# A change to a kernel

A Trainium2 kernel in raw Bass for eight cores. Each change is traced through the code before it is run; then its result is given, and at the end why.

## The inputs

The reference program's inputs, by name, type and shape, before any split over the cores:

~~~text
x: float32 [16, 64, 512]
ctx_4096: float32 [16, 64, 512]
mask_1x1xSxS2_bk0: bool [1, 1, 64, 64]
L0_ffn_weight: float32 [512, 512]
L0_ffn_bias: float32 [512]
L0_ffn_centroids: float32 [64, 512]
L0_ffn_assignments: int32 [512]
L1_xattn_Wq: float32 [512, 4096]
L1_xattn_Wk: float32 [512, 1024]
L1_xattn_Wv: float32 [512, 1024]
L1_xattn_Wo: float32 [4096, 512]
L1_xattn_q_norm_w: float32 [128]
L1_xattn_k_norm_w: float32 [128]
L1_ffn_W: float32 [512, 512]
L1_ffn_b: float32 [512]
L1_ffn_A: float32 [64, 512]
L1_ffn_B: float32 [512, 64]
L1_ffn_gate_w: float32 [4, 512]
L1_ffn_gate_b: float32 [4]
L2_xattn_Wq: float32 [512, 4096]
L2_xattn_Wk: float32 [512, 1024]
L2_xattn_Wv: float32 [512, 1024]
L2_xattn_Wo: float32 [4096, 512]
L2_ffn_W_gate: float32 [1376, 512]
L2_ffn_W_up: float32 [1376, 512]
L2_ffn_W_down: float32 [512, 1376]
L3_ffn_gate_w: int32 [512, 1792]
L3_ffn_gate_z: int32 [4, 1792]
L3_ffn_gate_s: float32 [4, 1792]
L3_ffn_up_w: int32 [512, 1792]
L3_ffn_up_z: int32 [4, 1792]
L3_ffn_up_s: float32 [4, 1792]
L3_ffn_down_w: int32 [1792, 512]
L3_ffn_down_z: int32 [14, 512]
L3_ffn_down_s: float32 [14, 512]
~~~

## The kernel

This version passes the check below. Parts that the changes do not touch are left out, as marked.

~~~python
from contextlib import ExitStack
import numpy as np
import concourse.bass as bass
from concourse import mybir
F32 = mybir.dt.float32
F32R = mybir.dt.float32r
BF16 = mybir.dt.bfloat16
I32 = mybir.dt.int32
U8 = mybir.dt.uint8
ALU = mybir.AluOpType
ACT = mybir.ActivationFunctionType
AX = mybir.AxisListType
P = 128
CORES = 8
B, C, N = 16, 64, 512
D = N
KT = D // P
T = B * C
NT = T // P
BATCHES = P // C
NC = 64
HG, HD, GROUPS = 4, 128, 8
FF = 1376
FQ = 1792
QT = FQ // P
UP = 32
RANKS = (0, 8, 16, 32, 64)
MR, RG = RANKS[-1], RANKS[-1] + 4
# ... lines 29 to 45 stand in the diff
        nothing = lambda eng, *more: None
        self.scalar = self.vector = self.gpsimd = self.tensor = self.vector_last = nothing
        self.sync = nothing
        self.beside = lambda eng, g: None
        self.steps_scalar = self.steps_vector = self.steps_tensor = self.steps_gpsimd = lambda eng, *more: {}
        self.scalar_early = self.vector_early = nothing
class Order:
    def __init__(self, eng, sem):
        self.eng, self.sem, self.count = eng, sem, 0
    def link(self, ins):
        ins.then_inc(self.sem, 1)
        self.count += 1
        self.eng.wait_ge(self.sem, self.count)
def run(schedule, parts):
    for step, i in schedule:
        if step in parts:
            parts[step](i)
# ... lines 63 to 67 left out
    for _ in range(3):
# ... lines 69 to 74 left out
def row_statistics(m, ve, order, x):
    order.link(ve.bn_stats(m.stats[:, :], x))
    order.link(ve.bn_aggr(m.mean_var[:, :], m.stats[:, :]))
    order.link(ve.tensor_scalar(m.var[:, :], m.mean_var[:, 1:2], EPS_LN, None, ALU.add))
def row_scales(m, ve, order):
    rsqrt(ve, order, m.rstd[:, :], m.var[:, :], m.bits[:, 0:1], m.half[:, 0:1], m.tmp[:, 0:1])
def scaled_rows(m, ve, dst, x):
    return ve.tensor_scalar(dst, x, m.mean_var[:, 0:1], m.rstd[:, 0:1], ALU.subtract, ALU.mult)
def normalise(m, ve, order, dst, x):
    row_statistics(m, ve, order, x)
    row_scales(m, ve, order)
    return scaled_rows(m, ve, dst, x)
def centre(m, ve, order, dst, x):
    row_statistics(m, ve, order, x)
    return ve.tensor_scalar(dst, x, m.mean_var[:, 0:1], None, ALU.subtract)
def normed(layer):
# ... lines 91 to 169 stand in the diff
        self.scope = ctx
# ... lines 171 to 177 stand in the diff
        self.bits = self.sb("rsqrt_bits", [P, 8], I32)
        self.half, self.tmp = self.sb("rsqrt_half", [P, 8]), self.sb("rsqrt_tmp", [P, 8])
        self.ones_row, self.ones_col = self.sb("ones_row", [1, P]), self.sb("ones_col", [P, 1])
        self.ps = [ctx.enter_context(nc.psum_tensor(f"bank{i}", [P, 512], F32)) for i in range(8)]
# ... lines 182 to 188 stand in the diff
        self.stream = Stream(self)
        self.qn, self.kn = self.sb("q_rows", [P, HG, HD]), self.sb("k_rows", [P, 2, HD])
        self.qT, self.kT = self.sb("qT", [P, BATCHES, HG, C]), self.sb("kT", [P, 2, P])
        self.v = self.sb("v_rows", [P, 2, 2, HD])
        self.prob, self.pT = self.sb("probs", [P, 4, P]), self.sb("probsT", [P, 512])
        self.o = self.sb("heads", [P, HG, BATCHES, C])
        self.group_sems = {h: self.sem(f"group_{h}") for h in (
            "q", "kv", "projected", "v_copied", "q_ready", "k_ready", "q_turned", "k_turned", "qT_copied", "kT_copied",
            "scores", "exp", "rtotal", "probs_gpsimd", "probs_vector", "probs_turned", "probT_copied", "heads", "heads_copied")}
    def sb(self, name, shape, dt=F32):
        return self.scope.enter_context(self.nc.sbuf_tensor(f"sb_{name}", shape, dt))
    def sem(self, name):
        return self.ctx.enter_context(self.nc.semaphore(name))
def turn_tokens(m, pe, layer, bank):
    pe.wait_ge(m.s_xn, normed(layer))
    for k in range(KT):
        last = pe.transpose(m.ps[bank][:, k * P:(k + 1) * P], m.xn[:, k * P:(k + 1) * P], m.ident[:, :])
# ... lines 206 to 216 stand in the diff
def context_and_clusters(m, beside):
    ph = Phase()
    SCALE, THRESHOLD, SHARPNESS = 1.0 / 8.0, 0.01, 10.0
    STEPS = BATCHES * KT
    BUFFERS = 2 * BATCHES
# ... lines 222 to 229 stand in the diff
    prob = [m.qn.rearrange("p h d -> p (h d)"), m.qT.rearrange("p b h r -> p (b h r)"), m.xn]
    pT = [m.prob, m.pT.rearrange("p (k n) -> p k n", k=KT)]
    nb = m.sb("l0_nbias", [P, 3])
    tot, rt = m.sb("l0_total", [P, 2, STEPS]), m.sb("l0_rtotal", [P, STEPS])
# ... lines 234 to 236 left out
    bias = m.sb("c0_bias", [1, D])
    dmx, dtot = m.sb("c0_max", [P, 1]), m.sb("c0_total", [P, 1])
    hits, qsel = m.sb("c0_hits", [P, NC]), m.sb("c0_row_hit", [P, 1])
    owner, ownerf = m.sb("c0_owner", [NC, D], I32), m.sb("c0_owner_f", [NC, D])
    mine, minef = m.sb("c0_partition", [NC, 1], I32), m.sb("c0_partition_f", [NC, 1])
    onehot, need = m.sb("c0_onehot", [NC, D]), m.sb("c0_needed", [NC, 1])
# ... lines 243 to 247 left out
    dense_sb = m.sb("c0_dense", [P, D])
    s_rows = [m.sem(f"l0_rows_loaded_{u}") for u in range(2)]
    s_batch = [m.sem(f"l0_batch_loaded_{u}") for u in range(BUFFERS)]
    s_high, s_low = m.sem("l0_high_parts"), m.sem("l0_low_parts")
    s_iota = m.sem("c0_iota")
    s_xn, s_score, s_nb, s_exp = m.sem("l0_xn"), m.sem("l0_scores"), m.sem("l0_nbias"), m.sem("l0_exp")
    s_turn, s_pT, s_val = m.sem("l0_probT"), [m.sem(f"l0_probT_copied_{u}") for u in range(2)], m.sem("l0_out")
    s_onorm, s_oT = m.sem("l0_out_normed"), m.sem("l0_out_turned")
    s_xn2, s_x2t, s_x2T = m.sem("c0_xn"), m.sem("c0_xn_turned"), m.sem("c0_xT")
    s_dot, s_shift, s_cexp, s_hits = m.sem("c0_dots"), m.sem("c0_shifted"), m.sem("c0_exp"), m.sem("c0_hits")
    s_cnt, s_miss, s_nmiss, s_flag = m.sem("c0_count"), m.sem("c0_missing_ready"), m.sem("c0_missing_sum"), m.sem("c0_flag")
    s_densec = m.sem("c0_dense_copied")
    s_dense, s_chitb, s_col, s_qsel = m.sem("c0_dense"), m.sem("c0_hit_wide"), m.sem("c0_column"), m.sem("c0_row_hit")
# ... lines 261 to 267 stand in the diff
        eng.dma_start(x2[u][:, :], m.d["x2"][n]).then_inc(s_batch[u], 16)
        eng.dma_start(c2[u][:, :], m.d["ctx2"][n]).then_inc(s_batch[u], 16)
    def load_rows(eng, j):
        u = j % 2
        eng.dma_start(ctxT[u][:, :, :], m.d["ctxT"][j].rearrange("p (k t) -> p k t", k=KT)).then_inc(s_rows[u], 16)
        eng.dma_start(x_rows[u][:, :], m.d["x"][j * P:(j + 1) * P, :]).then_inc(s_rows[u], 16)
    def sync(sp):
        load_batch(sp, 0)
        sp.dma_start(m.ident[:, :], m.d["ident"]).then_inc(m.s_ident, 16)
        for n in range(1, BUFFERS):
            load_batch(sp, n)
        load_rows(sp, 0)
        load_rows(sp, 1)
        sp.dma_start(m.ctxT_own[:, :, :], m.d["ctxT"][0].rearrange("p (k t) -> p k t", k=KT)).then_inc(m.s_const, 16)
        sp.dma_start(cen[:, :, :], m.d["c0_centroids"].rearrange("p (k c) -> p k c", k=KT)).then_inc(m.s_const, 16)
        sp.dma_start(bias[:, :], m.d["c0_bias"]).then_inc(m.s_const, 16)
        sp.dma_start(owner[:, :], m.d["c0_owner"].to_broadcast([NC, D])).then_inc(m.s_const, 16)
    ph.sync = sync
# ... lines 286 to 296 left out
    first = [("norm", (0, 1)), ("split", 0), ("norm", (1, BUFFERS)), ("split", 1)]
# ... lines 298 to 303 left out
    def further(eng, parts, j):
        eng.wait_ge(s_flag, j - 1)
# ... lines 306 to 310 left out
    def gpsimd(pool):
        def split(n):
            u, w = n % 2, n % BUFFERS
            pool.wait_ge(s_high, 2 * n + 1)
            pool.tensor_tensor(cs[u][second_half, :], c2[w][second_half, :], cs[u][second_half, :].bitcast(F32), ALU.subtract).then_inc(s_low, 1)
            pool.wait_ge(s_low, 2 * n + 1)
            pool.wait_ge(s_high, 2 * n + 2)
            pool.tensor_tensor(xs[1][u][:, :], x2[w][:, :], xs[0][u][:, :].bitcast(F32), ALU.subtract).then_inc(s_low, 1)
            pool.wait_ge(s_low, 2 * n + 2)
        parts = dict(split=split)
        run(first, parts)
        pool.iota(mine[:, :], [[0, 1]], base=0, channel_multiplier=1).then_inc(s_iota, 1)
        further(pool, parts, 2)
    ph.gpsimd = gpsimd
    def scalar(act):
# ... lines 326 to 329 left out
        def split(n):
# ... lines 331 to 344 left out
        def turn(s):
            if s % 2 == 0:
                act.wait_ge(s_turn, s + 1)
                if s >= 2:
                    act.wait_ge(s_val, s - 1)
                act.activation(pT[0][:, :, :], pT_ps[0][:, :].rearrange("p (k n) -> p k n", k=KT), ACT.Copy).then_inc(s_pT[0], 1)
# ... lines 351 to 364 left out
        parts = dict(load=load, split=split, scores=scores, turn=turn, xturn=xturn, dots=dots, dense=dense)
# ... lines 366 to 368 left out
    ph.scalar = scalar
    def vector(ve, after):
        order = Order(ve, s_order)
# ... lines 372 to 391 left out
        def split(n):
# ... lines 393 to 398 left out
        def turn(s):
            if s % 2 == 1:
                ve.wait_ge(s_turn, s + 1)
                if s >= 2:
                    ve.wait_ge(s_val, s - 1)
                ve.tensor_copy(pT[1][:, :, :], pT_ps[1][:, :].rearrange("p (k n) -> p k n", k=KT)).then_inc(s_pT[1], 1)
# ... lines 405 to 449 left out
        parts = dict(norm=norm, split=split, scores=scores, turn=turn, onorm=onorm, oturn=oturn, scales=scales, rows=rows, dots=dots,
# ... lines 451 to 460 left out
    ph.vector = vector
    def tensor(pe):
# ... lines 463 to 473 left out
        def turn(s):
            pe.wait_ge(s_exp, s + 1)
            if s == 0:
                pe.wait_ge(m.s_ident, 16)
            if s >= 2:
                pe.wait_ge(s_pT[s % 2], s // 2)
            for k in range(KT):
                last = pe.transpose(pT_ps[s % 2][:, k * P:(k + 1) * P], prob[s % SB][:, k * P:(k + 1) * P], m.ident[:, :])
            last.then_inc(s_turn, 1)
        def values(s):
            j, b, r = s // STEPS, s % STEPS // KT, s % KT
            if s % STEPS == 0:
                pe.wait_ge(s_rows[j % 2], 32 * (j // 2 + 1))
                if j:
                    pe.wait_ge(s_onorm, j)
            pe.wait_ge(s_pT[s % 2], s // 2 + 1)
            for k in range(KT):
                last = pe.matmul(o_ps[:, r * P + b * C:r * P + (b + 1) * C], pT[s % 2][:, k, :],
                                 ctxT[j % 2][:, k, b * C:(b + 1) * C], start=(k == 0), stop=(k == KT - 1))
            last.then_inc(s_val, 1)
# ... lines 494 to 525 left out
        parts = dict(scores=scores, turn=turn, values=values, oturn=oturn, xturn=xturn, dots=dots, dense=dense, count=count, check=check)
# ... lines 527 to 532 left out
    ph.tensor = tensor
    return ph
def attention(m, rotary, n, layer, beside):
    ph = Phase()
    G = GROUPS
    KV = 2 * HD
    KEYS = C if rotary else P
# ... lines 540 to 544 left out
    _, kv_ps, qT_ps, kT_ps, s_ps, pT_ps, o_ps, y_ps = m.ps
    q_ps = [y_ps if g == 1 else m.ps[0] for g in range(G)]
    S = lambda h: m.sem(f"{n}_{h}")
# ... lines 548 to 563 left out
    else:
# ... lines 565 to 569 left out
        s_kvT = S("kvT_ready")
    w_d = m.d[f"{n}_w"]
    queries = lambda g: [("q_first", g), ("q", g)]
    schedule = [("kv", 0), *queries(0), ("use_q", 0)] if rotary else [*queries(0), ("use_q", 0), ("kv", 0)]
    schedule += [*queries(1), ("turn_q", 0), ("turn_k", 0), ("use_q", 1), ("scores", 0), ("kv", 1), ("turn_p", 0), ("heads", 0)]
    for g in range(1, G):
        schedule += [("turn_q", g), ("turn_k", g)]
        schedule += [("q_first", g + 1)] if g + 1 < G else []
        schedule += [("scores", g)]
        schedule += [("q", g + 1), ("use_q", g + 1), ("kv", g + 1)] if g + 1 < G else [("project", g - 1)]
        schedule += [("keys_turn", 0)] if g + 1 == G else []
        schedule += [("turn_p", g)]
        schedule += [("keys_exp", 0)] if g + 2 == G else []
# ... lines 583 to 589 stand in the diff
    def stream():
        for step, g in schedule:
            first, last = {"q_first": (0, None), "q": (PIECE, s_q), "kv": (2 * PIECE, s_kv), "project": (3 * PIECE, s_wo)}.get(step, (0, None))
# ... lines 593 to 599 stand in the diff
        if rotary:
            sp.dma_start(cosk[:, :], m.d["cosk"]).then_inc(s_tab, 16)
            sp.dma_start(sink[:, :], m.d["sink"]).then_inc(s_tab, 16)
            for b in range(BATCHES):
                sp.dma_start(mask_in[b * C:(b + 1) * C, :], m.d["mask"]).then_inc(s_tab, 16)
        else:
            sp.dma_start(nw[:, :], m.d[f"{n}_norm_w"]).then_inc(s_tab, 16)
    ph.sync = sync
    def scalar_first(act):
        act.wait_ge(m.s_const, 64)
        for b in range(BATCHES):
            act.activation(kvT[:, :, b, 0, :], m.ctxT_own[:, :, b * C:(b + 1) * C], ACT.Copy).then_inc(s_kvT, 1)
    ph.scalar_first = scalar_first
    def over_total(eng, j):
        return eng.tensor_tensor(prob[:, j, :], prob[:, j, :], rt[:, j].unsqueeze(2).broadcast_to([P, 2, KEYS]), ALU.mult)
    def gpsimd(pool):
        def use_q(g):
            if rotary:
                pool.wait_ge(s_rot, g + 1)
                if g:
                    pool.wait_ge(s_qt, base + g)
                pool.tensor_tensor(qn[:, :, :], qa[:, :, :], qb[:, :, :], ALU.add).then_inc(s_qn, 1)
        def scores(g):
            pool.wait_ge(s_rt, base + g + 1)
            over_total(pool, slice(2, 4)).then_inc(s_pn, 1)
            beside.beside(pool, g)
        run(ph.schedule, dict(use_q=use_q, scores=scores, **beside.steps_gpsimd(pool)))
    ph.gpsimd = gpsimd
    def scalar(act):
        if not rotary:
            act.wait_ge(m.s_xT, turned(layer))
            for b in range(BATCHES):
                act.activation(kvT[:, :, b, 1, :], m.xT[:, :, b * C:(b + 1) * C], ACT.Copy).then_inc(s_kvT, 1)
        def use_q(g):
            if not rotary:
# ... lines 635 to 637 left out
                act.activation(sq[:, 0:HG, :], q_ps[g][:, :].rearrange("p (h d) -> p h d", h=HG), ACT.Square).then_inc(s_sq, 1)
        def kv(g):
# ... lines 640 to 642 left out
            else:
                src = kv_ps[:, :].rearrange("p (b w) -> p b w", b=2)
# ... lines 645 to 672 left out
        def turn_p(g):
            cols = 4 * KEYS
# ... lines 675 to 678 left out
        run(ph.schedule, dict(use_q=use_q, kv=kv, turn_q=turn_q, turn_k=turn_k, scores=scores, turn_p=turn_p, **beside.steps_scalar(act)))
        keep_turned(m, act, layer + 1, 0)
    ph.scalar = scalar
# ... lines 682 to 690 left out
    ph.vector_early = vector_early
    def vector(ve, order):
# ... lines 693 to 701 left out
        low, high = slice(0, half), slice(half, HD)
        def use_q(g):
            if rotary:
                src = q_ps[g][:, :].rearrange("p (h d) -> p h d", h=HG)
# ... lines 706 to 735 left out
        def scores(g):
# ... lines 737 to 739 left out
            if rotary:
                ve.wait_ge(s_th, g + 1)
                ve.tensor_tensor(prob[:, :, :], prob[:, :, :], mask[:, :].unsqueeze(1).broadcast_to([P, 4, KEYS]), ALU.add).then_inc(s_mk, 1)
# ... lines 743 to 751 left out
            over_total(ve, slice(0, 2)).then_inc(s_pv, 1)
        def heads(g):
# ... lines 754 to 756 left out
            src = o_ps[:, :].rearrange("p (b h r) -> p b h r", b=BATCHES, h=HG)
            ve.tensor_copy(o[:, :, :, :].rearrange("p h b r -> p b h r"), src).then_inc(s_oc, 1)
        run(ph.schedule, dict(use_q=use_q, kv=kv, scores=scores, heads=heads, **beside.steps_vector(ve, order)))
        ve.wait_ge(s_wo, base + G)
        order.link(ve.tensor_tensor(m.x_own[:, :], m.x_own[:, :], y_ps[:, :], ALU.add))
        (centre if rotary else normalise)(m, ve, order, m.xn[:, :], m.x_own[:, :]).then_inc(m.s_xn, 1)
        beside.vector_last(ve, order)
# ... lines 764 to 773 stand in the diff
            elif g > 1:
                pe.wait_ge(s_rot if rotary else s_qn, (0 if rotary else base) + g)
            queries_of(g, (0, 1)).then_inc(m.s_half, 1)
        def q(g):
            queries_of(g, (2, 3)).then_inc(s_q, 1)
        def kv(g):
# ... lines 780 to 787 left out
            for b in range(1 if rotary else BATCHES):
                for k in range(KT):
                    rows = m.ctxT_own[:, k, :] if rotary else kvT[:, k, b, :, :].rearrange("p s r -> p (s r)")
# ... lines 791 to 809 left out
        def scores(g):
# ... lines 811 to 814 left out
            for b in range(BATCHES):
                for hp in range(2):
                    at = hp * 2 + b if rotary else b * 2 + hp
# ... lines 818 to 820 left out
        def turn_p(g):
# ... lines 822 to 825 left out
            for j in range(2 if rotary else 4):
                src = prob[:, 2 * j:2 * j + 2, :].rearrange("p b k -> p (b k)") if rotary else prob[:, j, :]
# ... lines 828 to 843 left out
        def project(g):
            pe.wait_ge(s_oc, base + g + 1)
            for h in range(HG):
                if h % 2 == 0:
                    w = m.stream.plain(pe, f"{n}_wo{g}_{h // 2}")
                c = slice(h % 2 * D, (h % 2 + 1) * D)
                last = pe.matmul(y_ps[:, :], o[:, h, :, :].rearrange("p b r -> p (b r)"), w[:, c],
                                 start=(g == 0 and h == 0), stop=(g == G - 1 and h == HG - 1))
                if h == 1:
                    last.then_inc(m.s_half, 1)
            last.then_inc(s_wo, 1)
        run(ph.schedule[1:] if rotary else ph.schedule, dict(q_first=q_first, q=q, kv=kv, turn_q=turn_q, turn_k=turn_k, scores=scores, turn_p=turn_p, heads=heads, project=project, **beside.steps_tensor(pe)))
        turn_tokens(m, pe, layer + 1, 0)
    ph.tensor = tensor
    return ph
def ranked_linear(m, after):
    ph = Phase()
    ag, bb, gb = m.sb("r1_a_gate", [P, KT, RG]), m.sb("r1_b", [MR + 1, D]), m.sb("r1_gate_b", [P, 4])
# ... lines 862 to 864 left out
    hg_ps, y_ps, rT_ps = m.ps[1], m.ps[2], m.ps[3]
    S = lambda h: m.sem(f"r1_{h}")
    s_small, s_init, s_hg, s_nb, s_ex, s_rk, s_rT, s_rc, s_y, s_w = (S(h) for h in (
# ... lines 868 to 874 stand in the diff
        sp.dma_start(bb[:, :], m.d["r1_b"]).then_inc(s_small, 16)
        sp.dma_start(gb[:, :], m.d["r1_gate_b"].to_broadcast([P, 4])).then_inc(s_small, 16)
    ph.sync = sync
    def scalar(act):
# ... lines 879 to 881 left out
        act.activation(rT[0:MR, :], rT_ps[0:MR, 0:P], ACT.Copy).then_inc(s_rc, 1)
        keep_turned(m, act, 4, 5)
    ph.scalar = scalar
    def vector(ve, order):
# ... lines 886 to 905 left out
        ve.wait_ge(s_y, 1)
        order.link(ve.tensor_tensor(m.x_own[:, :], m.x_own[:, :], y_ps[:, :], ALU.add))
        centre(m, ve, order, m.xn[:, :], m.x_own[:, :]).then_inc(m.s_xn, 1)
    ph.vector = vector
    def tensor(pe):
        pe.wait_ge(m.s_xT, turned(3))
# ... lines 912 to 919 left out
        last.then_inc(s_w, 1)
# ... lines 921 to 924 left out
        pe.matmul(y_ps[:, :], rT[:, :], bb[:, :], start=False, stop=True).then_inc(s_y, 1)
        after.tensor(pe, early=True)
        turn_tokens(m, pe, 4, 5)
    ph.tensor = tensor
    return ph
def gated_feedforward(m, beside):
    ph = Phase()
    chunks = [(c, min(512, FF - c)) for c in range(0, FF, 512)]
    blocks = [(i, min(P, FF - i)) for i in range(0, FF, P)]
# ... lines 934 to 944 stand in the diff
        return [f"f2_{step}{c}_{h}" for h in range(2 if step in ("gate", "up") else len(pairs(c)))] if step != "turn" else []
    def stream():
        for step, c in schedule:
            names = pieces(step, c)
            for h, name in enumerate(names):
                ends = {"gate": s_g, "up": s_u, "down": s_y}[step]
                used = (ends, c + 1) if h + 1 == len(names) else next_half(m)
                if step == "down":
# ... lines 953 to 976 stand in the diff
            w = chunks[c][1]
            act.wait_ge(s_g, c + 1)
            if c >= 2:
                act.wait_ge(s_hid, c - 1)
            if c == 0:
                act.wait_ge(s_scales, 1)
# ... lines 983 to 995 stand in the diff
            at, w = chunks[c]
# ... lines 997 to 1049 stand in the diff
    ph = Phase()
    ek, ekT = m.sb("n3_k_exp", [P, D]), m.sb("n3_kT", [P, KT, P])
    HEADS = P // 8
    kvm = m.sb("n3_kv_heads", [P, P + HEADS])
    blocks, eq = m.sb("n3_blocks", [P, P]), m.v.rearrange("p a b d -> p (a b d)")
    mx, nb, tot, rt = (m.sb(f"n3_{h}", [P, 1]) for h in ("max", "nbias", "total", "rtotal"))
    rden, y = m.kn[:, 0, 0:KT * HEADS].rearrange("p (k h) -> p k h", k=KT), m.pT[:, :].rearrange("p (k h e) -> p k h e", k=KT, h=HEADS)
    ctx = m.sb("n3_ctx", [P, D])
    kT_ps, kv_ps, y_ps, yT_ps = m.ps[1], m.ps[2], m.ps[2], m.ps[3:5]
    S = lambda h: m.sem(f"n3_{h}")
    s_in, s_nb, s_ek, s_kt, s_kT, s_kv, s_kvm, s_eq, s_yT, s_yn, s_y = (S(h) for h in (
        "loaded", "nbias", "k_exp", "k_turned", "kT_copied", "kv", "kv_masked", "q_exp", "yT", "y_over_den", "y"))
    def load(sp):
        sp.dma_start(blocks[:, :], m.d["blocks"]).then_inc(s_in, 16)
        sp.dma_start(ctx[:, :], m.d["ctx"]).then_inc(s_in, 16)
    ph.load = load
    def steps_scalar(act):
        def keys_exp(_):
            act.wait_ge(s_nb, 1)
            act.activation(ek[:, :], ctx[:, :], ACT.Exp, bias=nb[:, 0:1], accum_out=tot[:, :]).then_inc(s_ek, 1)
        def keys_turn(_):
            act.wait_ge(s_kt, 1)
            act.activation(ekT[:, :, :], kT_ps[:, :].rearrange("p (k c) -> p k c", k=KT), ACT.Copy).then_inc(s_kT, 1)
        return dict(keys_exp=keys_exp, keys_turn=keys_turn)
    ph.steps_scalar = steps_scalar
    def steps_vector(ve, order):
        def keys(_):
            ve.wait_ge(s_in, 32)
            order.link(ve.tensor_reduce(mx[:, :], ctx[:, :], AX.X, ALU.max))
            ve.tensor_scalar(nb[:, :], mx[:, :], -1.0, None, ALU.mult).then_inc(s_nb, 1)
        return dict(keys=keys)
    ph.steps_vector = steps_vector
    def vector_masked(ve, order):
# ... lines 1083 to 1085 left out
        ve.tensor_copy(kvm[:, P:P + HEADS], blocks[:, :].rearrange("p (h e) -> p h e", h=HEADS)[:, :, 0]).then_inc(s_kvm, 1)
        ve.scalar_tensor_tensor(kvm[:, 0:P], kv_ps[:, 0:P], rt[:, 0:1], blocks[:, :], ALU.mult, ALU.mult).then_inc(s_kvm, 1)
    ph.vector_masked = vector_masked
    def steps_tensor(pe):
# ... lines 1090 to 1094 left out
        def keys_values(_):
# ... lines 1096 to 1099 left out
        return dict(keys_turn=keys_turn, keys_values=keys_values)
    ph.steps_tensor = steps_tensor
# ... lines 1102 to 1104 left out
    ph.scalar = scalar
    def vector(ve, order):
        beside.vector_early(ve)
        for h in range(2):
            ks = slice(2 * h, 2 * h + 2)
            src = yT_ps[h][:, 0:2 * (P + HEADS)].rearrange("p (k n) -> p k n", k=2)
# ... lines 1111 to 1119 left out
    ph.vector = vector
# ... lines 1121 to 1134 left out
    ph.tensor = tensor
    return ph
def quantised_feedforward(m):
    ph = Phase()
# ... lines 1139 to 1141 left out
    xT, rem, out_acc = m.xT, m.qn, m.prob
    xp = [m.sb(f"f3_x_part_{i}", [P, KT, P], BF16) for i in range(PARTS)]
    in_group = m.sb("f3_in_group", [P, QT, UP + KT])
    xs, hs = m.sb("f3_x_sums", [UP + KT, 2, P]), m.sb("f3_hidden_sums", [QT, P])
# ... lines 1146 to 1151 left out
    LAG = 4
    sil = m.sb("f3_silu", [P, 2, P])
    hid, hrem = (m.sb(f"f3_{h}", [P, DEEP, P]) for h in ("hidden", "hidden_rest"))
    hp = [m.sb(f"f3_hidden_part_{i}", [P, DEEP, P], BF16) for i in range(PARTS)]
    scaled = [a.rearrange("p b h r -> p (b h) r").rearrange("p (g x) r -> p g (x r)", g=KT) for a in (m.qT,)] + [m.pT[:, :].rearrange("p (g t) -> p g t", g=KT)]
    g_ps, u_ps, corr_ps, d_ps = m.ps[0:2], m.ps[2:4], m.ps[4], m.ps[5:7]
    misc_ps = m.ps[7]
    S = lambda h: m.sem(f"f3_{h}")
    s_w = [S(f"w_loaded_{i}") for i in range((QT + 3) // 4)]
    s_small, s_sz = S("small_loaded"), S("scale_zero_ready")
    s_parts, s_rem, s_xs, s_xsc = S("x_parts"), S("x_rest"), S("x_sums"), S("x_sums_copied")
    s_g, s_u, s_acc, s_sil, s_hid, s_hp0, s_hp1, s_hp2, s_hrem = (S(h) for h in (
# ... lines 1164 to 1167 left out
    s_d, s_dacc, s_hs, s_hsc, s_y = (S(h) for h in ("down", "down_scaled", "hidden_sums", "hidden_sums_copied", "y"))
# ... lines 1169 to 1171 left out
    ph.clear = clear
# ... lines 1173 to 1175 left out
        for dst, src in ((sgu[:, :, :, :], m.d["f3_scales"].rearrange("p (j t g) -> p j t g", j=2, t=QT)),
                         (sd[:, :, :], m.d["f3_down_scales"].rearrange("p (k g) -> p k g", k=KT)),
                         (sz[gate_rows, :], m.d["f3_gate_scale_rows"]), (sz_z[gate_rows, :], m.d["f3_gate_zero_rows"]),
                         (sz[up_rows, :], m.d["f3_up_scale_rows"]), (sz_z[up_rows, :], m.d["f3_up_zero_rows"]),
                         (in_group[:, :, :], m.d["f3_in_group"].rearrange("p (t g) -> p t g", t=QT)),
                         (szd[:, :], m.d["f3_down_scale_rows"]), (szd_z[:, :], m.d["f3_down_zero_rows"])):
            sp.dma_start(dst, src).then_inc(s_small, 16)
    ph.load = load
    def load_weights(pool, i):
        pool.dma_start(w[:, 2 * i:2 * i + 2, :], m.d["f3_w"][2 * i:2 * i + 2].rearrange("t p n -> p t n")).then_inc(s_w[i // 2], 16)
    ph.load_weights = load_weights
    schedule = []
    schedule = [("zero", 0)]
# ... lines 1189 to 1194 left out
    def gpsimd(pool):
        def gate_up(t):
            u = t % 2
            pool.wait_ge(s_us, t + 1)
            pool.tensor_tensor(scaled[u][:, 0:2, :], scaled[u][:, 0:2, :], scaled[u][:, 2:4, :], ALU.add).then_inc(s_add, 1)
            pool.wait_ge(s_add, 3 * t + 1)
            pool.tensor_tensor(scaled[u][:, 0, :], scaled[u][:, 0, :], scaled[u][:, 1, :], ALU.add).then_inc(s_add, 1)
            pool.wait_ge(s_add, 3 * t + 2)
            pool.tensor_tensor(acc[:, u, 1, :], acc[:, u, 1, :], scaled[u][:, 0, :], ALU.add).then_inc(s_add, 1)
        def hidden(t):
            w = t % DEEP
            pool.wait_ge(s_hp0, t + 1)
            pool.tensor_tensor(hrem[:, w, :], hid[:, w, :], hp[0][:, w, :], ALU.subtract).then_inc(s_hrem, 1)
        def last_parts(t):
            w = t % DEEP
            pool.wait_ge(s_hp1, t + 1)
            pool.tensor_tensor(hp[2][:, w, :], hrem[:, w, :], hp[1][:, w, :], ALU.subtract).then_inc(s_hp2, 1)
        run(schedule, dict(gate_up=gate_up, hidden=hidden, last_parts=last_parts))
    ph.gpsimd = gpsimd
    def scalar(act):
        act.wait_ge(m.s_turned, turned(7))
        src = m.ps[0][:, :].rearrange("p (k t) -> p k t", k=KT)
# ... lines 1217 to 1239 left out
        def hidden(t):
# ... lines 1241 to 1249 left out
        run(schedule, dict(zero=zero, gate_up=gate_up, hidden=hidden, last_parts=last_parts))
        act.wait_ge(s_hs, QT)
        act.activation(hs[:, :], misc_ps[0:QT, P:2 * P], ACT.Copy).then_inc(s_hsc, 1)
    ph.scalar = scalar
    def scale_zeros(ve, i):
        ve.wait_ge(s_small, 144)
        dst, zero = ((sz[0:KT, :], sz_z[0:KT, :]), (sz[UP:UP + KT, :], sz_z[UP:UP + KT, :]), (szd[:, :], szd_z[:, :]))[i]
        ve.scalar_tensor_tensor(dst, zero, -1.0, dst, ALU.mult, ALU.mult).then_inc(s_sz, 1)
    ph.scale_zeros = scale_zeros
    def vector(ve, order):
# ... lines 1260 to 1265 left out
        def gate_up(t):
# ... lines 1267 to 1270 left out
            before = t - LAG
            if before >= 0:
                ve.wait_ge(s_d, before + 1)
            for g in range(KT):
                gate = ve.scalar_tensor_tensor(a, g_ps[u][:, g * P:(g + 1) * P], sgu[:, 0, t, g:g + 1], a, ALU.mult, ALU.add)
# ... lines 1276 to 1280 left out
        def hidden(t):
# ... lines 1282 to 1287 left out
        def add_down(t, k):
            a, ps = out_acc[:, k, :], d_ps[t % 2][:, k * P:(k + 1) * P]
# ... lines 1290 to 1298 left out
        def down(t):
# ... lines 1300 to 1303 left out
        run(schedule, dict(gate_up=gate_up, hidden=hidden, down=down))
        ve.wait_ge(s_y, 1)
        ve.tensor_tensor(m.x_own[:, :], m.x_own[:, :], m.ps[1][:, :], ALU.add).then_inc(m.s_x, 1)
    ph.vector = vector
    def tensor(pe):
# ... lines 1309 to 1334 left out
        def down(t):
# ... lines 1336 to 1346 left out
        run(schedule, dict(zero=zero, gate_up=gate_up, down=down))
# ... lines 1348 to 1353 left out
        last.then_inc(s_y, 1)
    ph.tensor = tensor
    return ph
def build(nc, dram, out):
    with ExitStack() as ctx:
        m = Memory(nc, ctx, dram)
        m.f3_w = m.sb("f3_w", [P, QT, 3 * D], BF16)
        s_stored = m.sem("stored")
        beside, beside_first, beside_latent, beside_gated, beside_linear = (Phase() for _ in range(5))
        rotary = attention(m, True, "a2", 4, beside)
        with ExitStack() as m.scope:
            first, latent, ranked = context_and_clusters(m, beside_first), attention(m, False, "a1", 2, beside_latent), ranked_linear(m, rotary)
        m.scope = ctx
        gated, linear, quantised = gated_feedforward(m, beside_gated), linear_attention(m, beside_linear), quantised_feedforward(m)
        for layer in (first, latent, ranked, rotary, gated):
            layer.stream()
# ... lines 1370 to 1373 left out
        beside_latent.beside, beside_latent.vector_early = beside_gpsimd, rotary.vector_early
        def clear_late(pool, g):
            if g == 0:
                quantised.clear(pool)
        beside.beside = clear_late
        def load_late(sp):
            sp.wait_ge(m.group_sems["q"], GROUPS + 1)
# ... lines 1381 to 1402 stand in the diff
        layers = [first, latent, ranked, rotary, gated, linear, quantised]
        block = ctx.enter_context(nc.Block())
        @block.sync
        def _(sp):
            for layer in layers:
                layer.sync(sp)
            m.stream.load(sp)
            sp.wait_ge(m.s_x, 1)
            sp.dma_start(out, m.x_own[:, :]).then_inc(s_stored, 16)
            sp.wait_ge(s_stored, 16)
        @block.scalar
        def _(act):
# ... lines 1415 to 1417 left out
        def _(ve):
# ... lines 1419 to 1424 left out
        def _(pool):
# ... lines 1426 to 1428 left out
        def _(pe):
# ... lines 1430 to 1432 left out
def lay_out(v):
# ... lines 1434 to 1441 left out
    for name, layer in (("a1", "L1"), ("a2", "L2")):
# ... lines 1443 to 1454 left out
    gate, up, down = a["L2_ffn_W_gate"].T, a["L2_ffn_W_up"].T, a["L2_ffn_W_down"].T
# ... lines 1456 to 1476 left out
    for core in range(CORES):
# ... lines 1478 to 1493 left out
~~~

## The check

Each version is built for the chip and then run in the instruction-level simulator with its race detector on. The run must end, and the outputs must be finite and agree with the reference within bounds. A version can fail by a data race, a semaphore race, a deadlock, NaN or inf, wrong values, a read of memory that it has not written, or a refusal by the build. The simulator fills memory that was never written with NaN and refuses most reads of bytes that still belong to an earlier tile. The race detector takes semaphore waits and drains, with what follows from them, as order. Queue order serves between TensorE's matmuls and transposes, except in the row-tile case below; on another engine it does not order a compute instruction's write after an earlier compute instruction's read, whatever the distance. It also counts as data races, when nothing orders them, two engines on one PSUM bank and 32-partition quadrant, reads included; two matmuls from different row tiles of one tiling mode into one bank and quadrant; and two Pool instructions in which different Q7 cores both read or both write the same 16 partitions, the cores being counted from each operand's start partition. A wait on an engine's compute instruction covers its earlier compute instructions. Most reads of SBUF or PSUM bytes last written under another tensor's name are refused, padding included.

## Change 1, to the kernel above

~~~diff
--- before.py
+++ after.py
@@ -29,17 +29,10 @@
 EPS_LN = 1e-5
 MAGIC = 0x5F3759DF
 PIECE = 2 * D
-RAW, SPLIT = 8, 4
-AHEAD = SPLIT - 1
-def first_products(m, pe, layer, ps, ks, w, width, wait):
-    columns = [slice(i * width, (i + 1) * width) for i in range(len(ks))]
-    for k, c in zip(ks, columns):
-        pe.matmul(ps, m.xh[:, k, :], w[0][:, c], start=(k == 0), stop=False)
-        pe.matmul(ps, m.xh[:, k, :], w[1][:, c], start=False, stop=False)
-    if wait:
-        pe.wait_ge(m.s_xl, low_ready(layer))
-    for k, c in zip(ks, columns):
-        last = pe.matmul(ps, m.xl[:, k, :], w[0][:, c], start=False, stop=(k == KT - 1))
+RAW = 8
+def products(m, pe, ps, ks, w, width):
+    for i, k in enumerate(ks):
+        last = pe.matmul(ps, m.xT[:, k, :], w[:, i * width:(i + 1) * width], start=(k == 0), stop=(k == KT - 1))
     return last
 class Phase:
     def __init__(self):
@@ -91,79 +84,28 @@
     return layer - 1
 def turned(layer):
     return (2, 3, 4, 5, 7).index(layer) + 1
-SPLIT_LAYERS = (5,)
-def low_ready(layer):
-    return SPLIT_LAYERS.index(layer) + 1
 class Piece:
     def __init__(self, rows, cols, src, used):
         self.rows, self.cols, self.src, self.used = slice(0, rows), slice(0, cols), src, used
-        self.k, self.low, self.low_ready = None, {}, {}
 class Stream:
     def __init__(self, m):
         self.raw = [m.sb(f"weights_{i}", [P, PIECE]) for i in range(RAW)]
-        self.hi = [m.sb(f"weights_high_{i}", [P, PIECE], F32R) for i in range(SPLIT)]
-        self.lo = [m.sb(f"weights_low_{i}", [P, PIECE], F32R) for i in range(SPLIT)]
         self.loaded = [m.sem(f"weights_{i}_loaded") for i in range(RAW)]
-        self.s_high = m.sem("weights_high")
-        self.s_low = {e: m.sem(f"weights_low_{e}") for e in ("vector", "gpsimd")}
-        self.order, self.splits, self.at, self.between = [], [], {}, {}
-    def add(self, name, rows, cols, src, used, split=True, by_vector=0.375):
+        self.order, self.at, self.between = [], {}, {}
+    def add(self, name, rows, cols, src, used):
         self.at[name] = len(self.order)
-        piece = Piece(rows, cols, src, used)
-        self.order.append(piece)
-        if split:
-            piece.k = k = len(self.splits)
-            self.splits.append(piece)
-            mid = int(by_vector * cols)
-            piece.low = {e: c for e, c in (("vector", slice(0, mid)), ("gpsimd", slice(mid, cols))) if c.start < c.stop}
-            piece.low_ready = {e: (self.s_low[e], sum(e in q.low for q in self.splits)) for e in piece.low}
-    def wait_loaded(self, eng, n):
-        eng.wait_ge(self.loaded[n % RAW], 16 * (n // RAW + 1))
+        self.order.append(Piece(rows, cols, src, used))
     def load(self, sp):
         for n, piece in enumerate(self.order):
             if n in self.between:
                 self.between[n](sp)
             if n >= RAW:
-                former = self.order[n - RAW]
-                for done in [former.used] if former.k is None else former.low_ready.values():
-                    sp.wait_ge(*done)
+                sp.wait_ge(*self.order[n - RAW].used)
             sp.dma_start(self.raw[n % RAW][piece.rows, piece.cols], piece.src).then_inc(self.loaded[n % RAW], 16)
     def plain(self, pe, name):
         n = self.at[name]
-        self.wait_loaded(pe, n)
+        pe.wait_ge(self.loaded[n % RAW], 16 * (n // RAW + 1))
         return self.raw[n % RAW]
-    def high(self, act, k):
-        if k < len(self.splits):
-            piece = self.splits[k]
-            n = self.order.index(piece)
-            self.wait_loaded(act, n)
-            if k >= SPLIT:
-                act.wait_ge(*self.splits[k - SPLIT].used)
-            act.activation(self.hi[k % SPLIT][piece.rows, piece.cols], self.raw[n % RAW][piece.rows, piece.cols], ACT.Copy).then_inc(self.s_high, 1)
-    def low(self, eng, who, k):
-        if k < len(self.splits) and who in self.splits[k].low:
-            piece = self.splits[k]
-            n = self.order.index(piece)
-            eng.wait_ge(self.s_high, k + 1)
-            r, c = piece.rows, piece.low[who]
-            eng.tensor_tensor(self.lo[k % SPLIT][r, c], self.raw[n % RAW][r, c], self.hi[k % SPLIT][r, c].bitcast(F32),
-                              ALU.subtract).then_inc(self.s_low[who], 1)
-    def parts(self, pe, name):
-        piece = self.order[self.at[name]]
-        for done in piece.low_ready.values():
-            pe.wait_ge(*done)
-        return self.hi[piece.k % SPLIT], self.lo[piece.k % SPLIT]
-    def with_splits(self, schedule, pieces, before=0):
-        out = []
-        for step, i in schedule:
-            ks = [self.order[self.at[name]].k for name in pieces(step, i)]
-            splits = [("split", k + AHEAD) for k in ks]
-            out += splits[:before] + [(step, i)] + splits[before:]
-        return out
-def split_product(pe, ps, x, w, start, stop):
-    pe.matmul(ps, x[0], w[0], start=start, stop=False)
-    pe.matmul(ps, x[0], w[1], start=False, stop=False)
-    return pe.matmul(ps, x[1], w[0], start=False, stop=stop)
 class Memory:
     def __init__(self, nc, ctx, dram):
         self.nc, self.ctx, self.d = nc, ctx, dram
@@ -171,7 +113,6 @@
         self.ctxT_own = self.sb("ctx_turned_own", [P, KT, P])
         self.xn = self.sb("x_normed", [P, D])
         self.xT = self.sb("x_normed_turned", [P, KT, P])
-        self.xh, self.xl = (self.sb(f"x_turned_{h}", [P, KT, P], F32R) for h in ("high", "low"))
         self.ident = self.sb("ident", [P, P])
         self.stats, self.mean_var = self.sb("ln_stats", [P, 6]), self.sb("ln_mean_var", [P, 2])
         self.var, self.rstd = self.sb("ln_var", [P, 1]), self.sb("ln_rstd", [P, 1])
@@ -182,7 +123,6 @@
         self.s_const, self.s_ident, self.s_ones = self.sem("constants_loaded"), self.sem("ident_loaded"), self.sem("ones_ready")
         self.s_order = self.sem("vector_order")
         self.s_xn, self.s_turned, self.s_xT = self.sem("x_normed"), self.sem("x_turned"), self.sem("xT_ready")
-        self.s_xl = self.sem("x_turned_low_ready")
         self.s_x, self.s_half = self.sem("x_final"), self.sem("first_half_used")
         self.halves = 0
         self.x_own, self.s_own = self.sb("x_own", [P, D]), self.sem("x_own_ready")
@@ -206,11 +146,7 @@
     last.then_inc(m.s_turned, 1)
 def keep_turned(m, act, layer, bank):
     act.wait_ge(m.s_turned, turned(layer))
-    dst = m.xh if layer in SPLIT_LAYERS else m.xT
-    act.activation(dst[:, :, :], m.ps[bank][:, :].rearrange("p (k t) -> p k t", k=KT), ACT.Copy).then_inc(m.s_xT, 1)
-def keep_low(m, ve, layer, bank):
-    ve.wait_ge(m.s_xT, turned(layer))
-    ve.tensor_tensor(m.xl[:, :, :], m.ps[bank][:, :].rearrange("p (k t) -> p k t", k=KT), m.xh[:, :, :].bitcast(F32), ALU.subtract).then_inc(m.s_xl, 1)
+    act.activation(m.xT[:, :, :], m.ps[bank][:, :].rearrange("p (k t) -> p k t", k=KT), ACT.Copy).then_inc(m.s_xT, 1)
 def next_half(m):
     m.halves += 1
     return m.s_half, m.halves
@@ -222,8 +158,8 @@
     x_rows = [m.sb(f"l0_x_rows_{u}", [P, D]) for u in range(2)]
     ctxT = [m.sb(f"l0_ctx_turned_{u}", [P, KT, P]) for u in range(2)]
     x2, c2 = ([m.sb(f"l0_{h}_twice_{u}", [P, D]) for u in range(BUFFERS)] for h in ("x", "ctx"))
-    xs = [[w[:, 0:D] for w in parts[0:2]] for parts in (m.stream.hi, m.stream.lo)]
-    cs = [w[:, 0:D] for w in m.stream.hi[2:4]]
+    xs = [[m.sb(f"l0_x_{h}_{u}", [P, D], F32R) for u in range(2)] for h in ("high", "low")]
+    cs = [m.sb(f"l0_ctx_split_{u}", [P, D], F32R) for u in range(2)]
     first_half, second_half = slice(0, C), slice(C, P)
     stats, mean_var = m.sb("l0_stats", [P, BUFFERS, 6]), m.sb("l0_mean_var", [P, BUFFERS, 2])
     var, rstd = m.sb("l0_var", [P, BUFFERS]), m.sb("l0_rstd", [P, BUFFERS])
@@ -261,7 +197,7 @@
     s_oown, s_order = m.sem("c0_owner_ready"), m.sem("l0_vector_order")
     def stream():
         for h in range(2):
-            m.stream.add(f"c0_w{h}", P, PIECE, m.d["c0_w"][:, h * PIECE:(h + 1) * PIECE], (s_dense, 1), split=False)
+            m.stream.add(f"c0_w{h}", P, PIECE, m.d["c0_w"][:, h * PIECE:(h + 1) * PIECE], (s_dense, 1))
     ph.stream = stream
     def load_batch(eng, n):
         u = n % BUFFERS
@@ -583,7 +519,7 @@
         schedule += [("project", g - 1)] if g + 1 < G else []
         schedule += [("heads", g)]
         schedule += [("keys", 0)] if g + 3 == G else []
-    schedule += [("keys_values", 0), ("ahead", 0), ("project", G - 1)]
+    schedule += [("keys_values", 0), ("project", G - 1)]
     def pieces(step, g):
         return {"q_first": [f"{n}_wq{g}_0"], "q": [f"{n}_wq{g}_1"], "kv": [f"{n}_wkv{g}"],
                 "project": [f"{n}_wo{g}_0", f"{n}_wo{g}_1"]}.get(step, [])
@@ -593,7 +529,7 @@
             names = pieces(step, g)
             for h, name in enumerate(names):
                 used = (last, base + g + 1) if last and h + 1 == len(names) else next_half(m)
-                m.stream.add(name, P, PIECE, w_d[g][:, first + h * PIECE:first + (h + 1) * PIECE], used, split=False)
+                m.stream.add(name, P, PIECE, w_d[g][:, first + h * PIECE:first + (h + 1) * PIECE], used)
         ph.schedule = schedule
     ph.stream = stream
     def sync(sp):
@@ -764,10 +700,7 @@
     ph.vector = vector
     def tensor(pe, early=False):
         def queries_of(g, ks):
-            w = m.stream.plain(pe, f"{n}_wq{g}_{ks[0] // 2}")
-            for i, k in enumerate(ks):
-                last = pe.matmul(q_ps[g][:, :], m.xT[:, k, :], w[:, i * D:(i + 1) * D], start=(k == 0), stop=(k == KT - 1))
-            return last
+            return products(m, pe, q_ps[g][:, :], ks, m.stream.plain(pe, f"{n}_wq{g}_{ks[0] // 2}"), D)
         def q_first(g):
             if g == 0:
                 pe.wait_ge(m.s_xT, turned(layer))
@@ -868,7 +801,7 @@
         "small_loaded", "init", "hg", "nbest", "exp", "ranked", "rankedT", "rankedT_copied", "y", "w_used"))
     def stream():
         for h in range(2):
-            m.stream.add(f"r1_w{h}", P, PIECE, m.d["r1_w"][:, h * PIECE:(h + 1) * PIECE], (s_w, 1), split=False)
+            m.stream.add(f"r1_w{h}", P, PIECE, m.d["r1_w"][:, h * PIECE:(h + 1) * PIECE], (s_w, 1))
     ph.stream = stream
     def sync(sp):
         sp.dma_start(ag[:, :, :], m.d["r1_a_gate"].rearrange("p (k n) -> p k n", k=KT)).then_inc(s_small, 16)
@@ -934,11 +867,11 @@
     PER = 512 // P
     sil = [m.sb(f"f2_silu_{u}", [P, 512]) for u in range(2)]
     hid = m.sb("f2_hidden", [P, FF])
-    hTh, hTl = (m.sb(f"f2_hiddenT_{h}", [P, len(blocks), P], F32R) for h in ("high", "low"))
+    hT = m.sb("f2_hiddenT", [P, len(blocks), P])
     g_ps, u_ps, hT_ps, y_ps = m.ps[1:3], m.ps[3:5], m.ps[5:7], m.ps[7]
     S = lambda h: m.sem(f"f2_{h}")
-    s_g, s_u, s_sil, s_hid, s_ht, s_hT, s_y = (S(h) for h in ("gate", "up", "silu", "hidden", "hidden_turned", "hiddenT_high", "y"))
-    s_hTl, s_scales = S("hiddenT_low"), S("row_scales")
+    s_g, s_u, s_sil, s_hid, s_ht, s_hT, s_y = (S(h) for h in ("gate", "up", "silu", "hidden", "hidden_turned", "hiddenT_copied", "y"))
+    s_scales = S("row_scales")
     pairs = lambda c: [blocks[b:min(b + 2, c * PER + PER)] for b in range(c * PER, min(len(blocks), (c + 1) * PER), 2)]
     schedule = [("gate", 0), ("up", 0), ("gate", 1), ("up", 1), ("turn", 0), ("gate", 2), ("up", 2), ("turn", 1), ("down", 0), ("down", 1), ("turn", 2), ("down", 2)]
     def pieces(step, c):
@@ -953,24 +886,23 @@
                     pair = pairs(c)[h]
                     b = c * PER + 2 * h
                     if pair[-1][1] == P:
-                        m.stream.add(name, P, len(pair) * D, m.d["f2_down"][:, b * D:(b + len(pair)) * D], used, by_vector=0.625)
+                        m.stream.add(name, P, len(pair) * D, m.d["f2_down"][:, b * D:(b + len(pair)) * D], used)
                     else:
                         assert len(pair) == 1
-                        m.stream.add(name, pair[0][1], D, m.d["f2_down_rest"], used, by_vector=0.625)
+                        m.stream.add(name, pair[0][1], D, m.d["f2_down_rest"], used)
                 else:
                     at, width = chunks[c]
                     first = KT * at + h * KT // 2 * width
-                    m.stream.add(name, P, KT // 2 * width, m.d[f"f2_{step}"][:, first:first + KT // 2 * width], used, by_vector=0.625)
-        ph.schedule = m.stream.with_splits(schedule, pieces, before=1)
+                    m.stream.add(name, P, KT // 2 * width, m.d[f"f2_{step}"][:, first:first + KT // 2 * width], used)
     ph.stream = stream
-    def turned_blocks(c, dst):
+    def turned_blocks(c):
         mine = blocks[c * PER:(c + 1) * PER]
         full = sum(rows == P for _, rows in mine)
         first = c * PER
-        out = [(dst[:, first:first + full, :], hT_ps[c % 2][:, 0:full * P].rearrange("p (b t) -> p b t", t=P))]
+        out = [(hT[:, first:first + full, :], hT_ps[c % 2][:, 0:full * P].rearrange("p (b t) -> p b t", t=P))]
         if full < len(mine):
             rows = mine[-1][1]
-            out += [(dst[0:rows, first + full, :], hT_ps[c % 2][0:rows, full * P:(full + 1) * P])]
+            out += [(hT[0:rows, first + full, :], hT_ps[c % 2][0:rows, full * P:(full + 1) * P])]
         return out
     def scalar(act):
         def gate(c):
@@ -983,13 +915,12 @@
             act.activation(sil[c % 2][:, 0:w], g_ps[c % 2][:, 0:w], ACT.Silu, scale=m.rstd[:, 0:1]).then_inc(s_sil, 1)
         def turn(c):
             act.wait_ge(s_ht, c + 1)
-            for dst, src in turned_blocks(c, hTh):
+            for dst, src in turned_blocks(c):
                 last = act.activation(dst, src, ACT.Copy)
             last.then_inc(s_hT, 1)
-        run(ph.schedule, dict(gate=gate, turn=turn, split=lambda k: m.stream.high(act, k)))
+        run(schedule, dict(gate=gate, turn=turn))
     ph.scalar = scalar
     def vector(ve, order):
-        keep_low(m, ve, 5, 0)
         row_scales(m, ve, order)
         ve.sem_inc(s_scales, 1)
         def up(c):
@@ -997,53 +928,43 @@
             ve.wait_ge(s_sil, c + 1)
             ve.wait_ge(s_u, c + 1)
             ve.scalar_tensor_tensor(hid[:, at:at + w], u_ps[c % 2][:, 0:w], m.rstd[:, 0:1], sil[c % 2][:, 0:w], ALU.mult, ALU.mult).then_inc(s_hid, 1)
-        def turn(c):
-            ve.wait_ge(s_hT, c + 1)
-            for (low, src), (high, _) in zip(turned_blocks(c, hTl), turned_blocks(c, hTh)):
-                last = ve.tensor_tensor(low, src, high.bitcast(F32), ALU.subtract)
-            last.then_inc(s_hTl, 1)
         def down(c):
             beside.beside(ve, c)
-        run(ph.schedule, dict(up=up, turn=turn, down=down, split=lambda k: m.stream.low(ve, "vector", k)))
+        run(schedule, dict(up=up, down=down))
         ve.wait_ge(s_y, len(chunks))
         order.link(ve.tensor_tensor(m.x_own[:, :], m.x_own[:, :], y_ps[:, :], ALU.add))
         normalise(m, ve, order, m.xn[:, :], m.x_own[:, :]).then_inc(m.s_xn, 1)
     ph.vector = vector
-    def gpsimd(pool):
-        run(ph.schedule, dict(split=lambda k: m.stream.low(pool, "gpsimd", k)))
-    ph.gpsimd = gpsimd
     def tensor(pe):
         pe.wait_ge(m.s_xT, turned(5))
-        def products(c, name, ps, done):
+        def project(c, name, ps, done):
             w = chunks[c][1]
             if c >= 2:
                 pe.wait_ge(s_hid, c - 1)
             for h in range(2):
-                parts = m.stream.parts(pe, f"{name}{c}_{h}")
-                last = first_products(m, pe, 5, ps[c % 2][:, 0:w], (2 * h, 2 * h + 1), parts, w, name == "f2_gate" and c == 0 and h == 0)
+                last = products(m, pe, ps[c % 2][:, 0:w], (2 * h, 2 * h + 1), m.stream.plain(pe, f"{name}{c}_{h}"), w)
                 last.then_inc(*((done, 1) if h else (m.s_half, 1)))
         def gate(c):
-            products(c, "f2_gate", g_ps, s_g)
+            project(c, "f2_gate", g_ps, s_g)
         def up(c):
-            products(c, "f2_up", u_ps, s_u)
+            project(c, "f2_up", u_ps, s_u)
         def turn(c):
             pe.wait_ge(s_hid, c + 1)
             if c >= 2:
-                pe.wait_ge(s_hTl, c - 1)
+                pe.wait_ge(s_hT, c - 1)
             for at, (i, rows) in enumerate(blocks[c * PER:(c + 1) * PER]):
                 last = pe.transpose(hT_ps[c % 2][0:rows, at * P:(at + 1) * P], hid[:, i:i + rows], m.ident[:, :])
             last.then_inc(s_ht, 1)
         def down(c):
-            pe.wait_ge(s_hTl, c + 1)
+            pe.wait_ge(s_hT, c + 1)
             for h, pair in enumerate(pairs(c)):
-                hi, lo = m.stream.parts(pe, f"f2_down{c}_{h}")
+                w = m.stream.plain(pe, f"f2_down{c}_{h}")
                 for at, (_, rows) in enumerate(pair):
                     b = c * PER + 2 * h + at
                     cols = slice(at * D, (at + 1) * D)
-                    last = split_product(pe, y_ps[:, :], (hTh[0:rows, b, :], hTl[0:rows, b, :]), (hi[0:rows, cols], lo[0:rows, cols]),
-                                         b == 0, b == len(blocks) - 1)
+                    last = pe.matmul(y_ps[:, :], hT[0:rows, b, :], w[0:rows, cols], start=(b == 0), stop=(b == len(blocks) - 1))
                 last.then_inc(*((s_y, 1) if h + 1 == len(pairs(c)) else (m.s_half, 1)))
-        run(ph.schedule, dict(gate=gate, up=up, turn=turn, down=down))
+        run(schedule, dict(gate=gate, up=up, turn=turn, down=down))
     ph.tensor = tensor
     return ph
 def linear_attention(m, beside):
@@ -1381,22 +1302,7 @@
             linear.load(sp)
             quantised.load(sp)
         m.stream.between[m.stream.at["a2_wq0_1"] + RAW] = load_late
-        def ahead_scalar(act):
-            def ahead(_):
-                for k in range(AHEAD):
-                    m.stream.high(act, k)
-            return dict(ahead=ahead, **linear.steps_scalar(act))
-        def ahead_vector(ve, order):
-            def ahead(_):
-                for k in range(AHEAD):
-                    m.stream.low(ve, "vector", k)
-            return dict(ahead=ahead, **linear.steps_vector(ve, order))
-        def ahead_gpsimd(pool):
-            def ahead(_):
-                for k in range(AHEAD):
-                    m.stream.low(pool, "gpsimd", k)
-            return dict(ahead=ahead)
-        beside.steps_scalar, beside.steps_vector, beside.steps_tensor, beside.steps_gpsimd = ahead_scalar, ahead_vector, linear.steps_tensor, ahead_gpsimd
+        beside.steps_scalar, beside.steps_vector, beside.steps_tensor = linear.steps_scalar, linear.steps_vector, linear.steps_tensor
         beside.vector_last = linear.vector_masked
         beside_gated.beside = lambda ve, c: quantised.scale_zeros(ve, c // 2) if c != 1 else None
         beside_linear.vector_early = lambda ve: quantised.scale_zeros(ve, 2)
~~~

### Trace

1. The hunks, in order.
   - Constants: `SPLIT`, `AHEAD` and `first_products` go; `products` multiplies `m.xT` by a raw weight piece.
   - `Piece`/`Stream`: the `hi` and `lo` buffers, `s_high` and `s_low` go; `load` waits only on `order[n - RAW].used`.
   - `Memory`: `xh`, `xl` and `s_xl` go. `keep_turned` always writes `m.xT`; `keep_low` goes.
   - Layer 0: `xs` and `cs` become own F32R tensors instead of slices of stream buffers.
   - Attention: `("ahead", 0)` leaves the schedule; `queries_of` calls `products`.
   - `add` calls lose `split` and `by_vector`.
   - Gated feedforward: `hTh`/`hTl` become `hT`; the Vector `turn`, the Pool program and the `s_hTl` and `s_xl` waits go; PE uses plain fp32 weights.
   - `build`: the ahead helpers go; `beside.steps_*` take the linear ones directly.

2. Space. Removed: eight stream buffers of 1024*4 = 4096 bytes (32 KiB), `xh` and `xl` (4 KiB), and one hidden-turned tensor of 11*128*4 = 5632 bytes. Added: six tensors of 2048 bytes (12 KiB), inside `m.scope`. The total shrinks in both the permanent and the scoped part.

3. Layer 0 tensors. Is each part written under its own name before it is read? Pool writes `cs[u][second_half, :]` and `xs[1][u]`, reading `xs[0][u]` and `cs[u]` after `pool.wait_ge(s_high, ...)`. The code that writes the high halves is left out, but it uses the names `xs` and `cs`, whose list shapes are unchanged (two by two, and two). Separate buffers remove sharing with the stream and add none. The scoped bytes are reused by later layers, whose early writers (`load_late`, `clear_late`) start after rotary queries or scores, so after the ranked layer's `s_xn`.

4. Stream slots. Does a raw slot wait for its new reader? Gated pieces come in schedule order: gate0 (2), up0 (2), gate1 (2), up1 (2), gate2, up2, down0, down1, down2, 18 in all. For `f2_gate1_0` the piece eight back is `a2_wo2_0` (up0 2, gate0 2, wo3 2, wo2 2); its `used` is an `s_half` value raised on the matmul in `project` at `h == 1`. For `f2_gate2_0` it is `f2_gate0_0`, whose `used` is an `s_half` value raised after its last matmul. For `f2_down2_1` it is `f2_down0_0` (between them: up2 2, down0_1, down1 2, down2_0, with gate2 before them; the eighth back lies in gate2/up2). Correcting that last count: after gate2 and up2 come six down pieces, so eight before the sixth is `f2_up2_0`'s predecessor pair, piece 17-8 = 9, which is `f2_gate2_1`, with `used` = (`s_g`, 3). Either way the wait is on a PE completion, and TensorE matmuls complete in program order by the Trainium skill's TensorE page. PE consumes in the order the pieces load, so no cycle forms here.

5. Gated shapes. FF = 1376 gives chunks 512, 512, 352 and 11 blocks, the last of 96 rows. Gate piece width is 2*512 = 1024 at most, so `w[:, i*width:(i+1)*width]` fits `PIECE`. `hT[0:96, 10, :]` is the only part of block 10 that ACT writes, and `down` reads `hT[0:rows, b, :]` with rows = 96: no unwritten partition is read. Flags: k = 0 starts, k = 3 stops in each of g, u; `y_ps` starts at b = 0 and stops at b = 10. Operands are all fp32 in SBUF with PSUM output.

6. Turn banks. `turn(2)` on PE writes `hT_ps[0]` after `pe.wait_ge(s_hT, 1)`, and ACT is now the bank's only reader; `s_hT` is raised on ACT's last copy of the chunk, covering the earlier one. `down(c)` waits `s_hT` c+1. Both close.

7. Vector's removed wait. `keep_low` waited for `s_xT` at turned(5). Now `row_scales` follows `vector_masked` at once and writes `m.rstd`. Could an older reader of `rstd` be live? Vector has already passed `ve.wait_ge(s_wo, base + G)`, the last rotary projection, which follows the queries and heads that rotary's use of scales feeds. `m.var` was written through `order.link`. The lines of rotary that use `rstd` are left out; nothing printed shows an unordered one.

8. PE's removed wait. The former first product had `pe.wait_ge(m.s_xl, low_ready(layer))` in gate 0, h = 0. `s_xl` was raised by Vector's `keep_low`, at the head of gated's Vector program. A wait on an engine's compute instruction covers its earlier compute instructions, so it also ordered PE after Vector's previous work. Which work lies between `s_xn` and `keep_low`? Rotary ends with `centre(...).then_inc(m.s_xn, 1)`, then `beside.vector_last(ve, order)`, which is `linear.vector_masked`.

9. What `vector_masked` touches: `ve.scalar_tensor_tensor(kvm[:, 0:P], kv_ps[:, 0:P], rt[:, 0:1], blocks[:, :], ...)` with `kv_ps` = `m.ps[2]`. Gated has `g_ps = m.ps[1:3]`, so `g_ps[1]` is bank 2 as well. PE `gate(1)` writes `ps[c % 2][:, 0:w]` = bank 2, columns 0 to 511, all four quadrants; Vector reads columns 0 to 127 there.

10. What orders `gate(1)` after that read? PE's waits up to it, in order:
   - `turn_tokens`: `s_xn` for layer 5, raised before `vector_masked`.
   - `pe.wait_ge(m.s_xT, turned(5))`: ACT's copy, which follows `s_turned`, which follows that same `s_xn`.
   - `gate(0)`, `up(0)`, `gate(1)`: `if c >= 2` is false for c = 0 and 1, so no `s_hid` wait.
   - `plain`: the load semaphores of gate0, up0 and gate1. Their DMAs wait on PE uses (step 4), and `load_late` waits on rotary's `q`; neither follows `vector_masked`.

   The first PE wait that does follow it is `pe.wait_ge(s_hid, 1)` in `turn(0)`, through `up(0)` on Vector, but the schedule is gate0, up0, gate1, up1, turn0: too late.

11. Could ACT or `s_scales` help? `s_scales` comes after `vector_masked`, but ACT's `gate(0)` waits for it after `s_xT` was raised, and PE does not wait for `s_sil`. `s_kvm` is raised by `vector_masked` itself; the printed gated PE program never waits on it. The start of `vector_masked` is left out, but the reading line and every gated PE wait are printed. So the overwrite of bank 2 and the read are unordered. The Trainium skill's PSUM page also makes a TensorE write against a VectorE read of one bank and quadrant a collision.

12. Other banks. Bank 1 held `kT_ps`; ACT's `keys_turn` copy precedes its `keep_turned`, so `s_xT` covers it. Bank 7 is read into `x_own` before `centre`, so `s_xn` covers it. Banks 3 and 4 served rotary's keys and scores, whose consumers precede the last projection. Only bank 2 is left open.

13. Weighing. Space, shapes, slots and the `hT` chain hold. The deleted `s_xl` wait also fenced `vector_masked` from gate chunk 1, and no remaining wait does so. The missing order exists on every schedule; a detector that goes by waits should report PE's `gate(1)` matmul against Vector's read of `kv_ps` in bank 2. The forecast is a data race.

Verdict before the run: it fails with a data race (chance of passing: 6 in 100).

### Result

The version failed with a data race.

~~~text
PsumBankConflict: PSUM bank conflict (core 0): PE WRITE(bank2) and the earlier DVE READ(bank2) both use PSUM bank 2, partitions 0-31, and nothing orders them: the earlier instruction is DVE instruction #461 and engine PE is only synchronized with DVE instructions through #458.
Prior Instruction I-2999 : DVE TensorScalarPtr out=[dt.float32@sb_n3_kv_heads_set:[[144, 128], [1, 128]]] in=[dt.float32@bank2_set:[[512, 128], [1, 128]], dt.float32@sb_n3_rtotal_set:[[1, 128], [1, 1]], dt.float32@sb_n3_blocks_set:[[128, 128], [1, 128]]] op0=AluOpType.mult reverse0=False op1=AluOpType.mult reverse1=False apply_transpose=False is_tensor_scalar_addr=False is_scalar_tensor_tensor=True is_tensor_tensor_scan=False negate_second_output=False  update:S[n3_kv_masked]++1
Current Instruction I-5771 :  PE Matmult wait:S[weights_0_loaded]>=192 out=[dt.float32@bank2_set:[[512, 128], [1, 512]]] in=[dt.float32@sb_weights_0_set:[[1024, 128], [1, 512]], dt.float32@sb_x_normed_turned_set:[[512, 128], [1, 128]]] start_tensor_calc=True stop_tensor_calc=False tile_size=(128, 128) tile_position=(0, 0) 
~~~

## Trying a fix

Steps 9 and 10 found this fault: DVE #461 is the `scalar_tensor_tensor` of `vector_masked` reading bank 2, and PE, synchronized only through #458, starts `gate(1)` there. The wait `weights_0_loaded` >= 192 fits piece 88, `f2_gate1_0`. A repair needs one PE wait behind that read.

~~~diff
--- before.py
+++ after.py
@@ -946,4 +946,6 @@
                 last.then_inc(*((done, 1) if h else (m.s_half, 1)))
         def gate(c):
+            if c == 1:
+                pe.wait_ge(s_scales, 1)
             project(c, "f2_gate", g_ps, s_g)
         def up(c):
~~~

Vector raises `s_scales` after `vector_masked` and `row_scales`, whose linked waits (likely, `rsqrt` being left out) cover the bank 2 read; ACT already relies on that count for `m.rstd`. PE reaches the wait after `keys_values`, and `row_scales` needs nothing from gated PE work, so no cycle forms. No space or count changes. The remaining risk is a second race that the first report hid, perhaps in left-out lines; the printed ones show none. Chance of passing: 91 in 100.

The patched version passed the check.

The pass confirms that the patch closes the bank 2 race and, in the simulator, that no second fault lay behind it; the patched version was not run on a chip. It cures the fault. `s_scales` also holds PE for `row_scales`, giving up that overlap; a wait in `gate(1)` for both counts of `s_kvm` would ask for `vector_masked` alone. The try's point about `rsqrt` rested on left-out lines.

## Why change 1 failed

The rule is in the check and the Trainium skill's PSUM page: accesses by two engines to one bank and quadrant need an order between them. Before the change `pe.wait_ge(m.s_xl, low_ready(layer))` gave it, and so did the split pieces' `s_low` waits, since Vector made its part of `f2_gate1_0` inside gated. On a chip, per that page, an overlap raises `PSUM_COLLISION` and mostly gives the reader wrong data; whether one occurs was not run.

The trace in hindsight. The forecast was right, with the right cause; steps 9 and 10 decided it.

Step 4 is false in "the piece eight back is `a2_wo2_0`" and its "wo3 2, wo2 2": `GROUPS` is 8, so the four last attention pieces are those of groups 6 and 7, and the piece is `a2_wo6_0`, also ended by `s_half`. Its first `f2_down0_0` is false too; it corrected itself to `f2_gate2_1`.

Step 8 names only `s_xl`; the `s_low` waits fenced the read as well.

Step 2 is false where it says that the scoped part shrinks too: the six layer 0 tensors add 12 KiB to it. Its sum with the permanent part shrinks, by 36 KiB less 12 KiB while the scope is open.

Steps 3 and 7 rested partly on left-out lines. The patched version's pass settles their doubts, and those about space and slots, for the simulator.

To carry over. When a change deletes a producer's compute instruction and the wait on it, list the compute instructions that engine ran earlier in its program, since the wait ordered their accesses too. Then check each buffer and each PSUM bank and quadrant that it read or wrote against the other engine's accesses that come before any remaining wait that covers those instructions; in PSUM a read against a read counts too.
